# A change to a kernel

A Trainium2 kernel in raw Bass. Each change is traced through the code before it is run; then its result is given, and at the end why.

## The inputs

From the reference program:

~~~python
kernel_name = 'mk_sandwich_d2_jaxref_r4_47f5c3'
~~~

The reference program's inputs, by name, type and shape:

~~~text
L0_attn_x: float32 [8, 1024, 256]
L0_attn_W_qkv: float32 [256, 768]
L0_attn_b_qkv: float32 [768]
L0_attn_W_proj: float32 [256, 256]
L0_attn_b_proj: float32 [256]
L0_ffn_weight: float32 [256, 256]
L0_ffn_disha: float32 [64, 256]
L1_attn_ln1_g: float32 [256]
L1_attn_ln1_b: float32 [256]
L1_attn_Wq: float32 [256, 1024]
L1_attn_Wk: float32 [256, 1024]
L1_attn_Wv: float32 [256, 1024]
L1_attn_Wo: float32 [1024, 256]
L1_attn_ln2_g: float32 [256]
L1_attn_ln2_b: float32 [256]
L1_attn_Wf1: float32 [256, 1024]
L1_attn_Wf2: float32 [1024, 256]
L1_ffn_Wg: float32 [256, 8]
L1_ffn_W1: float32 [8, 256, 1024]
L1_ffn_b1: float32 [8, 1024]
L1_ffn_W2: float32 [8, 1024, 256]
L1_ffn_b2: float32 [8, 256]
~~~

## The kernel

This version passes the check below. Parts that the changes do not touch are left out, as marked.

~~~python
from contextlib import ExitStack
import concourse.bass as bass
from concourse import mybir
F32 = mybir.dt.float32
BF16 = mybir.dt.bfloat16
F32R = mybir.dt.float32r
I32 = mybir.dt.int32
U32 = mybir.dt.uint32
ALU = mybir.AluOpType
ACT = mybir.ActivationFunctionType
AX = mybir.AxisListType
P = 128
B, T, D = 8, 1024, 256
N = B * T
# ... lines 15 to 17 left out
HALF = 512
EPS = 1e-5
EPS_DEN = 1e-6
NEG = -1e30
# ... lines 22 to 28 left out
H1, DH1 = 16, 64
# ... lines 30 to 32 left out
G4 = 4
SUP = T // (G4 * P)
DV = DH1 + 1
E, HE = 8, 1024
CAP = -(-N * 2 * 105 // (E * 100))
CT = -(-CAP // P)
SLOTS = E * CT * P
# ... lines 40 to 45 left out
        self.evacuated = [sem(f"{name}_evacuated{s}") for s in range(slots)]
    def slot(self, u):
        return u % self.slots
# ... lines 49 to 52 left out
    def wait_evacuated(self, eng, b, u):
        eng.wait_ge(self.evacuated[u % self.slots], b * self.per + self.start + u // self.slots + 1)
# ... lines 55 to 59 left out
class Chain:
    def __init__(self, sem, name, per):
        self.sem, self.per, self.at = sem(name), per, 0
    def link(self, eng, b, ins):
        self.at += 1
        ins.then_inc(self.sem, 1)
        eng.wait_ge(self.sem, b * self.per + self.at)
    def mark(self, ins):
        self.at += 1
        ins.then_inc(self.sem, 1)
    def wait(self, eng, b):
        eng.wait_ge(self.sem, b * self.per + self.at)
    def done(self):
        assert self.at == self.per, (self.sem.name, self.at)
# ... lines 74 to 77 left out
def build(nc, x, W_qkv, b_qkv, W_proj, b_proj, weight, disha, g1, be1, Wq, Wk, Wv, Wo, g2, be2,
          Wf1, Wf2, Wg, W1, b1, W2, b2, out):
    x_rows = x.rearrange("b t d -> (b t) d")
# ... lines 81 to 94 stand in the diff
            constants(nc, ident, ident_bf, minus_half)
# ... lines 96 to 110 stand in the diff
        with nc.Block() as block:
            @block.gpsimd
            def _(pool):
                nc.gpsimd.memset(ident[:, :], 0.0).then_inc(made, 1)
                nc.gpsimd.memset(ident_bf[:, :], 0.0).then_inc(made, 1)
                nc.gpsimd.memset(minus_half[:, :], -0.5).then_inc(made, 1)
                pool.wait_ge(made, 3)
                for m in (ident, ident_bf):
                    nc.gpsimd.affine_select(out=m[:, :], in_=m[:, :], compare_op=ALU.not_equal,
                                            fill=1.0, base=0, pattern=[[-1, P]],
                                            channel_multiplier=1).then_inc(made, 1)
                pool.wait_ge(made, 5)
class LayerNorm:
    def __init__(self, nc, ctx, sem, name, n, calls, minus_half, on_act=False):
        self.nc, self.n, self.calls, self.minus_half = nc, n, calls, minus_half
# ... lines 126 to 186 left out
def softmax_layer(nc, ident, minus_half, x_rows, W_qkv, b_qkv, W_proj, b_proj, weight,
# ... lines 188 to 203 left out
    with ExitStack() as ctx:
        def sb(name, shape, dt=F32):
            return ctx.enter_context(nc.sbuf_tensor(name, shape, dt))
        def sem(name):
            return ctx.enter_context(nc.semaphore(name))
        psum_r = ctx.enter_context(nc.psum_tensor("a_scores", [P, 3, 2, HALF], F32))
        psum_o = ctx.enter_context(nc.psum_tensor("a_out", [P, HALF], F32))
        psum_g = ctx.enter_context(nc.psum_tensor("a_general", [P, HALF], F32))
# ... lines 212 to 225 left out
        one = sb("one", [P, 1])
# ... lines 227 to 240 left out
        made = sem("a_masks_made")
# ... lines 242 to 295 left out
            def _(pool):
                nc.gpsimd.memset(mask[:, :], 0.0).then_inc(made, 1)
                pool.wait_ge(made, 1)
                nc.gpsimd.affine_select(out=mask[:, HALF - P:HALF], in_=mask[:, HALF - P:HALF],
                                        compare_op=ALU.is_ge, fill=NEG, base=0, pattern=[[-1, P]],
                                        channel_multiplier=1).then_inc(made, 1)
                pool.wait_ge(made, 2)
                for h2 in range(2):
                    rows = slice(64 * h2 + 32, 64 * h2 + 64)
                    nc.gpsimd.memset(k_st[rows, :, :].bitcast(F32), 1.0).then_inc(made, 1)
                    pool.wait_ge(made, 3 + h2)
            @block.tensor
            def _(pe):
                pe.wait_ge(load, 16 * (8 + 8 * HB))
                for c in range(CD):
                    for o in range(CD):
                        last = nc.tensor.transpose(psum_r[:, 0, c, o * P:(o + 1) * P],
                                                   weight_sb[:, o, c * P:(c + 1) * P], ident[:, :])
                last.then_inc(turned, 1)
# ... lines 315 to 362 left out
        G = Ring(sem, "a_general", 1, PER_G)
        R = Ring(sem, "a_scores", 3, PER_R)
# ... lines 365 to 397 left out
        with nc.Block() as block:
# ... lines 399 to 767 left out
            def _(dve):
# ... lines 769 to 839 left out
                        G.wait_evacuated(dve, r, U["P", tiles[-1] // 2])
# ... lines 841 to 910 left out
                def after(b):
# ... lines 912 to 917 left out
                    for call in range(3):
                        for i in range(4):
                            tail_statistics(b, b, GU_AFTER, call, (2 * i, 2 * i + 1))
# ... lines 921 to 927 stand in the diff
    assert SUP == 2
    NGR = B * SUP
    NCH = G4 * NG
    NQK = 2 * NP
# ... lines 932 to 951 left out
    with ExitStack() as ctx:
        def sb(name, shape, dt=F32):
            return ctx.enter_context(nc.sbuf_tensor(name, shape, dt))
        def sem(name):
            return ctx.enter_context(nc.semaphore(name))
        R = 3
        psum_g = ctx.enter_context(nc.psum_tensor("l_general", [P, R, HALF], F32))
        psum_a = ctx.enter_context(nc.psum_tensor("l_scores", [P, 2, HALF], F32))
        psum_n = ctx.enter_context(nc.psum_tensor("l_num", [P, 2, HALF], F32))
        psum_u = ctx.enter_context(nc.psum_tensor("l_update", [P, HALF], F32))
# ... lines 962 to 965 left out
        wg = sb("l_wg", [P, CD, E])
        affine = sb("l_affine", [P, CD, 4])
        keep = sb("l_keep", [P, P], BF16)
# ... lines 969 to 974 stand in the diff
        kT = sb("l_kT", [P, NP, HALF])
        kt = sb("l_k", [P, G4, E1])
        v_aug = sb("l_v", [P, G4, H1, DV])
        state = sb("l_state", [P, NP, 2 * DV])
        scores = sb("l_scores_kept", [P, 2, 2, 4, P])
        den = sb("l_den", [P, 2, 4])
# ... lines 981 to 983 left out
# ... lines 984 to 989 stand in the diff
# ... lines 990 to 996 left out
        with nc.Block() as block:
            @block.gpsimd
            def _(pool):
                nc.gpsimd.memset(keep[:, :], 1.0).then_inc(made, 1)
                pool.wait_ge(made, 1)
                nc.gpsimd.affine_select(out=keep[:, :], in_=keep[:, :], compare_op=ALU.is_ge,
# ... lines 1003 to 1009 stand in the diff
                dve.wait_ge(filled, 1)
        G = Ring(sem, "l_general", R, N_ALL)
        A = Ring(sem, "l_scores", 2, NCH)
        NUM = Ring(sem, "l_num", 2, NCH)
        UP = Ring(sem, "l_update", 1, NCH)
# ... lines 1015 to 1022 stand in the diff
# ... lines 1023 to 1029 left out
        den_chain = Chain(sem, "l_den_chain", 2 * NCH)
# ... lines 1031 to 1036 left out
        def group_view(dram):
            return dram.rearrange("(g j p) d -> g p j d", p=P, j=G4)
        def of_group(view, g):
            return view[bass.ds(g, 1), :, :, :].rearrange("a p j d -> p (a j) d")
# ... lines 1041 to 1046 left out
        with nc.Block() as block:
            @block.sync
            def _(sp):
# ... lines 1050 to 1056 stand in the diff
                                 w.rearrange("(c p) n -> p c n", p=P)).then_inc(raw_loaded[n], 16)
                    if n == 0:
                        for k, vec in enumerate((g1, be1, g2, be2)):
                            sp.dma_start(affine[:, :, k], vec.rearrange("(c p) -> p c", p=P),
                                         allow_slow_non_contiguous=True).then_inc(raw_loaded[0], 16)
                for dst, w in ((wo, Wo), (wf1, Wf1), (wf2, Wf2), (wg, Wg)):
                    sp.dma_start(dst[:, :, :], w.rearrange("(c p) n -> p c n", p=P)).then_inc(load, 16)
# ... lines 1064 to 1083 stand in the diff
                    for c in range(CD):
# ... lines 1085 to 1128 left out
                def split_product(out, lhs, rhs):
                    terms = [(c, a, b) for c in range(CD)
                             for a, b in (("hi", "hi"), ("hi", "lo"), ("lo", "hi"))]
                    for k, (c, a, b) in enumerate(terms):
# ... lines 1133 to 1138 stand in the diff
                def next_v(r, g, U):
                    pe.wait_ge(lo_ready, CD * g + CD)
                    for j in range(G4):
# ... lines 1142 to 1162 left out
                def group(g, b, s, U, first, last_group):
# ... lines 1164 to 1189 left out
                    for n in range(NCH):
# ... lines 1191 to 1197 left out
                        for p2 in range(2):
# ... lines 1199 to 1202 left out
                            for h2 in range(2):
                                h4 = 2 * p2 + h2
                                last = nc.tensor.matmul(
                                    psum_n[:, NUM.slot(n), h4 * DV:(h4 + 1) * DV],
                                    scores[:, d % 2, h2, p % 4, :], v_aug[:, j, 4 * g4 + h4, :],
# ... lines 1208 to 1213 stand in the diff
                                                    kt[:, j, p * P:(p + 1) * P],
                                                    v_aug[:, j, 2 * p:2 * p + 2, :],
                                                    start=True, stop=True)
                        last.then_inc(UP.full[0], 1)
# ... lines 1218 to 1244 left out
                turn_last(NGR - 1, NGR - 1, units_after)
# ... lines 1246 to 1251 stand in the diff
                    for c in range(CD):
# ... lines 1253 to 1260 left out
                        ins.then_inc(G.evacuated[G.slot(u)], 1)
                def first_norms(g, s, call, stored=None):
                    src, dst, ready = ((x2[:, s, :, :], a3[:, s, :, :], a3_ready),
# ... lines 1264 to 1270 stand in the diff
                def next_v(r, U):
# ... lines 1272 to 1278 left out
                def group(g, b, s, U, first, last_group):
# ... lines 1280 to 1289 left out
                    for i in range(8):
# ... lines 1291 to 1293 left out
                        nc.scalar.copy(kt[:, j, half * HALF:(half + 1) * HALF],
                                       psum_g[:, G.slot(u), :]).then_inc(G.evacuated[G.slot(u)], 1)
                    for i in range(8):
# ... lines 1297 to 1303 stand in the diff
                                       ).then_inc(G.evacuated[G.slot(u)], 1)
                    if not last_group:
# ... lines 1306 to 1321 left out
            def _(pool):
# ... lines 1323 to 1328 left out
                def last_norms(g, s):
                    ln3.power(pool, g, 0)
                    pool.wait_ge(a3_normed, g + 1)
# ... lines 1332 to 1343 stand in the diff
                        nc.gpsimd.memset(state[:, :, :], 0.0).then_inc(cleared, 1)
# ... lines 1345 to 1352 left out
                low_weights(1)
# ... lines 1354 to 1359 stand in the diff
                    if k < 2:
# ... lines 1361 to 1363 left out
                def first_norms(g, b, s, part):
                    call, k = part // 3, part % 3
                    if part == 0:
                        dve.wait_ge(x2_loaded[s], b * 16 + 16)
                        chain1.at = 0
                    elif part == 3:
                        dve.wait_ge(a3_ready, g + 1)
                    src = a3 if call else x2
                    piece(ln1, dve, g, call, chain1, lambda j: src[:, s, j, :], k)
# ... lines 1373 to 1386 left out
                def high(r, g, U):
# ... lines 1388 to 1392 left out
                    for c in range(CD):
                        dve.wait_ge(diff_ready, CD * g + c + 1)
                        nc.vector.scalar_tensor_tensor(out=nT1["hi"][:, c, :], in0=whole[:, c, :],
                                                       scalar=SPLIT, in1=diff[:, c, :], op0=ALU.mult,
                                                       op1=ALU.subtract).then_inc(hi_ready, 1)
                def keep_logits(r, g, U):
# ... lines 1399 to 1407 stand in the diff
# ... lines 1408 to 1412 left out
                def add_a3(g, s, u0):
                    for i in range(2):
                        G.wait_full(dve, g, u0 + i)
                        nc.vector.tensor_tensor(a3[:, s, 2 * i:2 * i + 2, :],
# ... lines 1417 to 1419 left out
# ... lines 1420 to 1425 stand in the diff
                            last_norms(g - 1, 1 - s, LAST_NORMS.index(i))
                        u = U["QK"] + i
# ... lines 1428 to 1436 left out
                    for n in range(NCH):
# ... lines 1438 to 1440 left out
                        if n % 2 == 0 and n // 2 + 1 < NCH // 2:
                            mask_scores(g, n // 2 + 1)
# ... lines 1443 to 1450 stand in the diff
                                "p (h d) -> p h d", d=DH1),
# ... lines 1452 to 1459 stand in the diff
                            st = state[rows, 2 * g4:2 * g4 + 2, cols]
# ... lines 1461 to 1473 stand in the diff
# ... lines 1474 to 1490 left out
# ... lines 1491 to 1632 stand in the diff
    sizes = [CT // 5 + (i < CT % 5) for i in range(5)]
    GROUPS = [(sum(sizes[:i]), n) for i, n in enumerate(sizes)]
    NGR = len(GROUPS)
    NQ = 2 * NGR
    NW = 2 * CD * HE // HALF
# ... lines 1638 to 1655 left out
    with ExitStack() as ctx:
        def sb(name, shape, dt=F32):
            return ctx.enter_context(nc.sbuf_tensor(name, shape, dt))
        def sem(name):
            return ctx.enter_context(nc.semaphore(name))
# ... lines 1661 to 1667 left out
        rows = sb("e_rows", [P, 4, D])
# ... lines 1669 to 1672 left out
        w1 = {part: w[part][:, :, 0:NW // 2, :].rearrange("p s (c a) n -> p s c (a n)", c=CD)
              for part in w}
        w2 = {part: w[part][:, :, NW // 2:NW, :].rearrange("p s k (a n) -> p s (k a) n", n=D)
              for part in w}
# ... lines 1677 to 1705 left out
        with nc.Block() as block:
# ... lines 1707 to 1842 left out
            def _(dve):
# ... lines 1844 to 1903 left out
# ... lines 1904 to 1910 stand in the diff
    with ExitStack() as ctx:
        def sb(name, shape, dt=F32):
# ... lines 1913 to 1918 stand in the diff
        gathered = [sem(f"f_gathered{i}") for i in range(R)]
        x3_loaded = [sem(f"f_x3_loaded{i}") for i in range(R)]
        stored = [sem(f"f_stored{i}") for i in range(R)]
# ... lines 1922 to 1924 left out
        xv = x3_dram.rearrange("(g j p) d -> g p j d", p=P, j=XG)
        ov = out_rows.rearrange("(g j p) d -> g p j d", p=P, j=XG)
        with nc.Block() as block:
            @block.gpsimd
            def _(pool):
                def gather(g):
                    if g >= R:
# ... lines 1932 to 1941 stand in the diff
                for g in range(NG):
                    if g + 2 < NG:
                        gather(g + 2)
                    ln.power(pool, 0, g)
            @block.sync
            def _(sp):
                for g in range(NG):
                    if g >= R:
                        sp.wait_ge(stored[g % R], 16 * (g // R))
# ... lines 1951 to 1956 stand in the diff
                for s in stored:
# ... lines 1958 to 1975 stand in the diff
                    ln.wait_power(dve, 0, g)
                    for j in range(XG):
                        last = ln.apply(j, y1[:, r, j, :], y1[:, r, j, :])
                    chain.link(dve, 0, last)
                    dve.wait_ge(x3_loaded[r], 16 * (g // R + 1))
                    nc.vector.tensor_tensor(x3[:, r, :, :], x3[:, r, :, :], y1[:, r, :, :],
                                            ALU.add).then_inc(out_ready, 1)
                chain.done()
# ... lines 1984 to 2002 left out
~~~

## The check

Each version is built for the chip and then run in the instruction-level simulator with its race detector on. The run must end, and the outputs must be finite and agree with the reference within bounds. A version can fail by a data race, a semaphore race, a deadlock, NaN or inf, wrong values, a read of memory that it has not written, or a refusal by the build. The simulator fills memory that was never written with NaN and refuses most reads of bytes that still belong to an earlier tile.

## Change 1, to the kernel above

~~~diff
--- before.py
+++ after.py
@@ -81,14 +81,15 @@
     out_rows = out.rearrange("b t d -> (b t) d")
     x2_dram = nc.dram_tensor("x2_scratch", (N, D), F32).ap()
     x3_dram = nc.dram_tensor("x3_scratch", (N, D), F32).ap()
-    xf_dram = nc.dram_tensor("xf_scratch", (N, D), F32).ap()
     rows_dram = nc.dram_tensor("expert_rows_scratch", (SLOTS, D), F32).ap()
     y_dram = nc.dram_tensor("expert_out_scratch", (SLOTS + P, D), F32).ap()
     with ExitStack() as whole:
         def sb(name, shape, dt=F32):
             return whole.enter_context(nc.sbuf_tensor(name, shape, dt))
         ident = sb("ident", [P, P])
-        logits = sb("logits", [P, N // P, E])
+        gap = sb("gap", [P, N // P])
+        kept = sb("kept", [P, 2, N // P], BF16)
+        place = sb("row_of", [P, 2, N // P], I32)
         minus_half = sb("minus_half", [P, TT])
         with ExitStack() as ctx:
             ident_bf = ctx.enter_context(nc.sbuf_tensor("ident_bf", [P, P], BF16))
@@ -96,15 +97,9 @@
             softmax_layer(nc, ident, minus_half, x_rows, W_qkv, b_qkv, W_proj, b_proj,
                           weight, disha, x2_dram, rows_dram, y_dram)
         linear_layer(nc, ident, minus_half, x2_dram, g1, be1, Wq, Wk, Wv, Wo, g2, be2, Wf1, Wf2, Wg,
-                     x3_dram, xf_dram, logits)
-        with ExitStack() as ctx:
-            w1 = ctx.enter_context(nc.sbuf_tensor("w_first", [P, N // P], F32))
-            w2 = ctx.enter_context(nc.sbuf_tensor("w_second", [P, N // P], F32))
-            from1 = ctx.enter_context(nc.sbuf_tensor("from_first", [P, N // P], I32))
-            from2 = ctx.enter_context(nc.sbuf_tensor("from_second", [P, N // P], I32))
-            routing(nc, logits, xf_dram, rows_dram, w1, w2, from1, from2)
-            experts(nc, ident, rows_dram, W1, b1, W2, b2, y_dram)
-            combine(nc, minus_half, y_dram, x3_dram, w1, w2, from1, from2, out_rows)
+                     x3_dram, rows_dram, gap, kept, place)
+        experts(nc, ident, rows_dram, W1, b1, W2, b2, y_dram)
+        combine(nc, minus_half, y_dram, x3_dram, gap, kept, place, out_rows)
 def constants(nc, ident, ident_bf, minus_half):
     with ExitStack() as ctx:
         made = ctx.enter_context(nc.semaphore("c_made"))
@@ -921,7 +916,7 @@
                         summed(ln_t, b, chain_t)
                 turns(dve, turn, before, after)
 def linear_layer(nc, ident, minus_half, x2_dram, g1, be1, Wq, Wk, Wv, Wo, g2, be2, Wf1, Wf2, Wg,
-                 x3_dram, xf_dram, logits):
+                 x3_dram, rows_dram, gap, kept, place):
     NP = H1 // 2
     NG = H1 // 4
     ME = E1 // P
@@ -969,6 +964,8 @@
         x2 = sb("l_x2", [P, 2, G4, D])
         a3 = sb("l_a3", [P, 2, G4, D])
         norm = sb("l_norm", [P, G4, D])
+        with nc.sbuf_tensor("l_rows", [P, G4, D], F32) as rows:
+            pass
         nT1 = {part: sb(f"l_nT1_{part}", [P, CD, HALF], F32R) for part in ("hi", "lo")}
         nT2 = sb("l_nT2", [P, CD, HALF])
         qT = sb("l_qT", [P, NP, HALF])
@@ -984,6 +981,21 @@
         ex = o[:, :, :].rearrange("p s (a n) -> p (s a) n", n=HALF)
         whole = ex[:, 0:CD, :]
         diff = scores[:, 0, :, :, :].rearrange("p c h q -> p c (h q)")
+        ones = sb("l_ones", [P, P], BF16)
+        index = sb("l_index", [P, E])
+        lg = sb("l_logits", [P, G4, E])
+        t0 = sb("l_route", [P, 2, G4, E])
+        left = t0[:, 1, :, :]
+        best = sb("l_best", [P, 2, G4])
+        which = sb("l_which", [P, 2, G4])
+        picked = sb("l_picked", [P, 2, G4, E], BF16)
+        both = sb("l_both", [P, G4, E], BF16)
+        base = sb("l_base", [P, E])
+        one = sb("l_one", [P, 1])
+        count = lg
+        row = sb("l_row", [P, 2, G4])
+        to = sb("l_to", [P, 2, G4], I32)
+        COUNTS = 320
         load = sem("l_weights_loaded")
         raw_loaded = [sem(f"l_raw_weights_loaded{n}") for n in range(3)]
         made = sem("l_mask_made")
@@ -1003,7 +1015,12 @@
                                         fill=0.0, base=0, pattern=[[1, P]],
                                         channel_multiplier=-1).then_inc(made, 1)
                 nc.gpsimd.memset(state[:, :, :], 0.0).then_inc(made, 1)
-                pool.wait_ge(made, 3)
+                nc.gpsimd.memset(ones[:, :], 1.0).then_inc(made, 1)
+                nc.gpsimd.memset(one[:, :], 1.0).then_inc(made, 1)
+                nc.gpsimd.memset(base[:, :], -1.0).then_inc(made, 1)
+                for e in range(E):
+                    nc.gpsimd.memset(index[:, e:e + 1], float(e - E)).then_inc(made, 1)
+                pool.wait_ge(made, 6 + E)
             @block.vector
             def _(dve):
                 nc.vector.memset(v_aug[:, :, :, DH1:DV], 1.0).then_inc(filled, 1)
@@ -1015,8 +1032,17 @@
         x2_loaded = [sem(f"l_x2_loaded{i}") for i in range(2)]
         x3_ready = sem("l_x3_ready")
         xf_ready = sem("l_xf_ready")
+        rows_ready = sem("l_rows_ready")
+        picked_ready = sem("l_picked_ready")
+        counted = sem("l_counted")
+        to_ready = sem("l_to_ready")
+        scatter_begun = sem("l_scatter_begun")
+        rows_gone = sem("l_rows_gone")
+        x2_read = sem("l_x2_read")
+        scattered = [sem(f"l_scattered{k}") for k in range(2)]
+        route_chain = Chain(sem, "l_route_chain", 18)
+        COUNT_AT = 8
         x3_stored = sem("l_x3_stored")
-        xf_stored = sem("l_xf_stored")
         a3_ready = sem("l_a3_ready")
         a3_normed = sem("l_a3_normed")
         norm1_ready = sem("l_norm1_ready")
@@ -1050,7 +1076,7 @@
                 for ring in (G, A, NUM, UP):
                     ring.begin(sp)
                 sp.sem_inc(cleared, 1)
-                x2v, x3v, xfv = group_view(x2_dram), group_view(x3_dram), group_view(xf_dram)
+                x2v, x3v = group_view(x2_dram), group_view(x3_dram)
                 sp.dma_start(x2[:, 0, :, :], of_group(x2v, 0)).then_inc(x2_loaded[0], 16)
                 for n, w in enumerate((Wv, Wq, Wk)):
                     sp.dma_start(raw[n].rearrange("p (c a) n -> p c (a n)", c=CD),
@@ -1064,20 +1090,19 @@
                 def store(g, s):
                     sp.wait_ge(x3_ready, g + 1)
                     sp.dma_start(of_group(x3v, g), x2[:, s, :, :]).then_inc(x3_stored, 16)
-                    sp.wait_ge(xf_ready, g + 1)
-                    sp.dma_start(of_group(xfv, g), norm[:, :, :]).then_inc(xf_stored, 16)
                 def group(g, b, s, U, first, last):
                     if first:
                         sp.dma_start(x2[:, 1, :, :], of_group(x2v, 1)).then_inc(x2_loaded[1], 16)
                         return
                     store(g - 1, 1 - s)
                     if not last:
+                        sp.wait_ge(xf_ready, g)
+                        sp.sem_inc(x2_read, 1)
                         sp.wait_ge(x3_stored, g * 16)
                         sp.dma_start(x2[:, 1 - s, :, :], of_group(x2v, g + 1)).then_inc(x2_loaded[1 - s], 16)
                 groups(sp, group)
                 store(NGR - 1, 1)
                 sp.wait_ge(x3_stored, NGR * 16)
-                sp.wait_ge(xf_stored, NGR * 16)
             @block.tensor
             def _(pe):
                 def turn(g, u0, norm):
@@ -1133,6 +1158,18 @@
                         last = nc.tensor.matmul(out, lhs(a, c), rhs(b, c), start=(k == 0),
                                                 stop=(k == len(terms) - 1))
                     return last
+                def counts(g):
+                    pe.wait_ge(picked_ready, g + 1)
+                    flat = both[:, :, :].rearrange("p t e -> p (t e)")
+                    at = lambda t: psum_u[:, COUNTS + t * E:COUNTS + (G4 + 1) * E]
+                    nc.tensor.matmul(psum_u[:, COUNTS:COUNTS + E], keep[:, :], flat[:, 0:E],
+                                     start=True, stop=True, skip_group_check=True)
+                    for d in range(1, G4 + 1):
+                        last = nc.tensor.matmul(at(d), ones[:, :], flat[:, 0:(G4 + 1 - d) * E],
+                                                start=(d == 1), stop=True, skip_group_check=True)
+                    return nc.tensor.matmul(psum_u[:, COUNTS + E:COUNTS + G4 * E], keep[:, :],
+                                            flat[:, E:G4 * E], start=False, stop=True,
+                                            skip_group_check=True)
                 def turn_next(r, g, U):
                     pe.wait_ge(norm1_ready, g + 1)
                     turn(r, U["T1"], norm)
@@ -1208,6 +1245,8 @@
                                     start=False, stop=True, skip_group_check=True)
                         last.then_inc(NUM.full[NUM.slot(n)], 1)
                         UP.wait_free(pe, g, n)
+                        if n == COUNT_AT and not first:
+                            counts(g - 1)
                         for p2 in range(2):
                             p = 2 * g4 + p2
                             last = nc.tensor.matmul(psum_u[:, p2 * 2 * DV:(p2 + 1) * 2 * DV],
@@ -1246,6 +1285,8 @@
                 for c in range(CD):
                     G.wait_evacuated(pe, NGR - 1, units_after["T3"] + c)
                 last_logits(NGR - 1, units_after)
+                UP.wait_evacuated(pe, NGR - 1, NCH - 1)
+                counts(NGR - 1).then_inc(counted, 1)
             @block.scalar
             def _(act):
                 def turned(r, u0, nT, n):
@@ -1264,7 +1305,7 @@
                                        (a3[:, s, :, :], norm, norm1_ready))[call]
                     ln1.wait_power(act, g, call)
                     if call == 1 and stored is not None:
-                        act.wait_ge(xf_stored, stored)
+                        act.wait_ge(rows_ready, stored)
                     for j in range(G4):
                         last = ln1.apply(j, dst[:, j, :], src[:, j, :])
                     last.then_inc(ready, 1)
@@ -1297,7 +1338,7 @@
                         u = U["O"] + i
                         j, half = i // 2, i % 2
                         if not last_group and i in (0, 4):
-                            first_norms(g + 1, 1 - s, i // 4, None if first else g * 16)
+                            first_norms(g + 1, 1 - s, i // 4, None if first else g)
                         G.wait_full(act, g, u)
                         nc.scalar.copy(oT[:, 4 * half:4 * half + 4, j * P:(j + 1) * P],
                                        psum_g[:, G.slot(u), :].rearrange("p (m q) -> p m q", m=4)
@@ -1332,12 +1373,36 @@
                     nc.gpsimd.tensor_tensor(x2[:, s, :, :], x2[:, s, :, :], a3[:, s, :, :],
                                             ALU.add).then_inc(x3_ready, 1)
                     ln3.power(pool, g, 1)
+                def keep_rows(g, r, U):
+                    for u in range(U["QK"] + NQK - R, U["QK"] + NQK):
+                        G.wait_evacuated(pool, r, u)
+                    pool.wait_ge(xf_ready, g + 1)
+                    nc.gpsimd.tensor_tensor(
+                        rows[:, :, :], norm[:, :, :], one[:, :].rearrange(
+                            "p (j d) -> p j d", j=1).broadcast_to([P, G4, D]), ALU.mult
+                        ).then_inc(rows_ready, 1)
+                def scatter(g, src, copied=True):
+                    if copied:
+                        pool.wait_ge(rows_ready, g + 1)
+                    pool.wait_ge(to_ready, g + 1)
+                    pool.sem_inc(scatter_begun, 1)
+                    for j in range(G4):
+                        for k in range(2):
+                            nc.gpsimd.indirect_dma_start(
+                                out=rows_dram,
+                                out_offset=bass.IndirectOffsetOnAxis(ap=to[:, k, j:j + 1], axis=0),
+                                in_=src[:, j, :], in_offset=None,
+                                bounds_check=SLOTS - 1, oob_is_err=False).then_inc(scattered[k], 16)
                 def group(g, b, s, U, first, last_group):
                     if not first:
                         last_norms(g - 1, 1 - s)
+                        keep_rows(g - 1, g, U)
                     if not last_group:
                         for call in range(2):
                             ln1.power(pool, g + 1, call)
+                    if not first:
+                        scatter(g - 1, rows)
+                    if not last_group:
                         low(g + 1)
                     ln2.power(pool, g, 0)
                     if s == 1 and not last_group:
@@ -1354,6 +1419,9 @@
                 low_weights(2)
                 groups(pool, group)
                 last_norms(NGR - 1, 1)
+                scatter(NGR - 1, norm, copied=False)
+                for k in range(2):
+                    pool.wait_ge(scattered[k], NGR * G4 * 16)
             @block.vector
             def _(dve):
                 def piece(ln, dve, g, call, chain, tile, k):
@@ -1399,9 +1467,77 @@
                     for i in range(2):
                         u = U["L"] + i
                         G.wait_full(dve, r, u)
-                        dst = logits[:, bass.ds(g * G4 + 2 * i, 2), :]
-                        nc.vector.tensor_copy(dst, psum_g[:, G.slot(u), 0:2 * E].rearrange(
-                            "p (j e) -> p j e", j=2)).then_inc(G.evacuated[G.slot(u)], 1)
+                        nc.vector.tensor_copy(lg[:, 2 * i:2 * i + 2, :],
+                                              psum_g[:, G.slot(u), 0:2 * E].rearrange(
+                                                  "p (j e) -> p j e", j=2)).then_inc(G.evacuated[G.slot(u)], 1)
+                    G.wait_evacuated(dve, r, U["L"] + 1)
+                def over(t):
+                    return t.rearrange("p (t a) -> p t a", a=1).broadcast_to([P, G4, E])
+                ids = index[:, :].rearrange("p (a e) -> p a e", a=1).broadcast_to([P, G4, E])
+                def choose(g, step):
+                    k, t = step // 6, t0[:, 0, :, :]
+                    src = left if k else lg
+                    if step == 0:
+                        route_chain.at = 0
+                    else:
+                        route_chain.wait(dve, g)
+                    if step % 6 == 0:
+                        ins = nc.vector.tensor_reduce(best[:, k, :], src[:, :, :], AX.X, ALU.max)
+                    elif step % 6 == 1:
+                        ins = nc.vector.tensor_tensor(t, src[:, :, :], over(best[:, k, :]), ALU.is_equal)
+                    elif step % 6 == 2:
+                        ins = nc.vector.tensor_tensor(t, t, ids, ALU.mult)
+                    elif step % 6 == 3:
+                        ins = nc.vector.tensor_reduce(which[:, k, :], t, AX.X, ALU.min)
+                    elif step % 6 == 4:
+                        ins = nc.vector.tensor_tensor(picked[:, k, :, :], ids, over(which[:, k, :]),
+                                                      ALU.is_equal)
+                    elif step == 5:
+                        ins = nc.vector.scalar_tensor_tensor(out=left[:, :, :], in0=picked[:, 0, :, :],
+                                                             scalar=NEG, in1=lg[:, :, :],
+                                                             op0=ALU.mult, op1=ALU.add)
+                    else:
+                        nc.vector.tensor_tensor(gap[:, bass.ds(g * G4, G4)], best[:, 1, :],
+                                                best[:, 0, :], ALU.subtract)
+                        nc.vector.tensor_tensor(both[:, :, :], picked[:, 0, :, :], picked[:, 1, :, :],
+                                                ALU.add).then_inc(picked_ready, 1)
+                        return
+                    route_chain.mark(ins)
+                def take_counts(g):
+                    seen = psum_u[:, COUNTS:COUNTS + (G4 + 1) * E].rearrange("p (t e) -> p t e", e=E)
+                    route_chain.at = 11
+                    route_chain.mark(nc.vector.tensor_tensor(
+                        count[:, :, :], seen[:, 0:G4, :],
+                        base[:, :].rearrange("p (a e) -> p a e", a=1).broadcast_to([P, G4, E]), ALU.add))
+                    route_chain.wait(dve, g)
+                    route_chain.mark(nc.vector.tensor_tensor(base[:, :], base[:, :], seen[:, G4, :], ALU.add))
+                def locate(g, step):
+                    route_chain.wait(dve, g)
+                    tiles = bass.ds(g * G4, G4)
+                    if step == 0:
+                        ins = nc.vector.tensor_tensor(
+                            t0[:, :, :, :], picked[:, :, :, :],
+                            count[:, :, :].rearrange("p (a t) e -> p a t e", a=1).broadcast_to(
+                                [P, 2, G4, E]), ALU.mult)
+                    elif step == 1:
+                        ins = nc.vector.tensor_reduce(row[:, :, :], t0[:, :, :, :], AX.X, ALU.add)
+                    elif step == 2:
+                        ins = nc.vector.tensor_scalar(kept[:, :, tiles], row[:, :, :], float(CAP), None,
+                                                      ALU.is_lt)
+                    elif step == 3:
+                        ins = nc.vector.scalar_tensor_tensor(out=row[:, :, :], in0=which[:, :, :],
+                                                             scalar=float(CT * P), in1=row[:, :, :],
+                                                             op0=ALU.mult, op1=ALU.add)
+                    elif step == 4:
+                        ins = nc.vector.tensor_tensor(row[:, :, :], row[:, :, :], kept[:, :, tiles],
+                                                      ALU.mult)
+                    else:
+                        nc.vector.tensor_scalar(place[:, :, tiles], row[:, :, :], float(SLOTS), None,
+                                                ALU.add)
+                        nc.vector.tensor_scalar(to[:, :, :], row[:, :, :], float(SLOTS), None,
+                                                ALU.add).then_inc(to_ready, 1)
+                        return
+                    route_chain.mark(ins)
                 def mask_scores(g, d):
                     for h2 in range(2):
                         A.wait_full(dve, g, 2 * d + h2)
@@ -1420,6 +1556,8 @@
                                                 ALU.add).then_inc(G.evacuated[G.slot(u0 + i)], 1)
                     for i in range(2):
                         G.wait_evacuated(dve, g, u0 + i)
+                CHOOSE = {n: (2 * n, 2 * n + 1) for n in range(6)}
+                LOCATE = {COUNT_AT + 1 + n: (2 * n, 2 * n + 1) for n in range(3)}
                 def group(g, b, s, U, first, last_group):
                     for i in range(NQK):
                         if not first and i in LAST_NORMS:
@@ -1443,8 +1581,13 @@
                         NUM.wait_full(dve, g, n)
                         num = psum_n[:, NUM.slot(n), 0:4 * DV].rearrange("p (h d) -> p h d", d=DV)
                         den_chain.at = 2 * n
-                        den_chain.link(dve, g, nc.vector.tensor_scalar(den[:, 0, :], num[:, :, DH1],
-                                                                       EPS_DEN, None, ALU.max))
+                        den_chain.mark(nc.vector.tensor_scalar(den[:, 0, :], num[:, :, DH1],
+                                                               EPS_DEN, None, ALU.max))
+                        if not first and n in LOCATE:
+                            locate(g - 1, LOCATE[n][0])
+                        den_chain.wait(dve, g)
+                        if not first and n in CHOOSE:
+                            choose(g - 1, CHOOSE[n][0])
                         den_chain.link(dve, g, nc.vector.reciprocal(den[:, 1, :], den[:, 0, :]))
                         nc.vector.tensor_tensor(
                             o[:, j % 2, g4 * 4 * DH1:(g4 + 1) * 4 * DH1].rearrange(
@@ -1452,8 +1595,14 @@
                             num[:, :, 0:DH1],
                             den[:, 1, :].rearrange("p (h a) -> p h a", a=1).broadcast_to([P, 4, DH1]),
                             ALU.mult).then_inc(NUM.evacuated[NUM.slot(n)], 1)
+                        if not first and n in CHOOSE:
+                            choose(g - 1, CHOOSE[n][1])
+                        if not first and n in LOCATE:
+                            locate(g - 1, LOCATE[n][1])
                         NUM.wait_evacuated(dve, g, n)
                         UP.wait_full(dve, g, n)
+                        if n == COUNT_AT and not first:
+                            take_counts(g - 1)
                         up = psum_u[:, 0:4 * DV].rearrange("p (a d) -> p a d", a=2)
                         for h2 in range(2):
                             rows, cols = slice(64 * h2, 64 * h2 + 64), slice(h2 * DV, h2 * DV + DV)
@@ -1461,13 +1610,17 @@
                             last = nc.vector.tensor_tensor(st, st, up[rows, :, cols], ALU.add)
                         last.then_inc(UP.evacuated[0], 1)
                     if not last_group:
+                        if not first:
+                            for k in range(2):
+                                dve.wait_ge(scattered[k], g * G4 * 16)
+                            dve.sem_inc(rows_gone, 1)
                         high(g, g + 1, U)
                     add_a3(g, s, U["W"])
                     chain2.at = 0
                     ln2.variance(dve, g, 0, chain2, lambda j: a3[:, s, j, :])
                     ln2.wait_power(dve, g, 0)
                     if not first:
-                        dve.wait_ge(xf_stored, g * 16)
+                        dve.wait_ge(rows_ready, g)
                     for j in range(G4):
                         last = ln2.apply(j, norm[:, j, :], a3[:, s, j, :])
                     last.then_inc(norm2_ready, 1)
@@ -1491,142 +1644,12 @@
                 for part in range(8):
                     last_norms(NGR - 1, 1, part)
                 keep_logits(NGR - 1, NGR - 1, units_after)
-def routing(nc, logits, xf_dram, rows_dram, w1, w2, from1, from2):
-    NT = N // P
-    with ExitStack() as ctx:
-        def sb(name, shape, dt=F32):
-            return ctx.enter_context(nc.sbuf_tensor(name, shape, dt))
-        def sem(name):
-            return ctx.enter_context(nc.semaphore(name))
-        psum = ctx.enter_context(nc.psum_tensor("r_psum", [P, 2, HALF], F32))
-        before = sb("r_before", [P, P])
-        ones = sb("r_ones", [P, P])
-        index = sb("r_index", [P, E])
-        best = [sb("r_best", [P, NT]), sb("r_second", [P, NT])]
-        place = [sb("r_place_first", [P, NT]), sb("r_place_second", [P, NT])]
-        picked = [sb("r_picked_first", [P, NT, E]), sb("r_picked_second", [P, NT, E])]
-        left = sb("r_left", [P, NT, E])
-        t0 = sb("r_t0", [P, NT, E])
-        both = sb("r_both", [P, NT, E])
-        count = [sb("r_count0", [P, NT, E]), sb("r_count1", [P, NT, E])]
-        kept = sb("r_kept", [P, NT])
-        row = sb("r_row", [P, NT])
-        gap = sb("r_gap", [P, NT])
-        gate = [sb("r_gate_first", [P, NT]), sb("r_gate_second", [P, NT])]
-        to = [sb("r_to_first", [P, NT], I32), sb("r_to_second", [P, NT], I32)]
-        XG = 4
-        xf = sb("r_xf", [P, 4, XG, D])
-        made = sem("r_made")
-        step = sem("r_step")
-        gap_ready = sem("r_gap_ready")
-        exp_ready = sem("r_exp_ready")
-        picked_ready = sem("r_picked_ready")
-        counted = sem("r_counted")
-        to_ready = sem("r_to_ready")
-        xf_loaded = [sem(f"r_xf_loaded{i}") for i in range(4)]
-        scattered = [sem(f"r_scattered{i}") for i in range(4)]
-        def spread(t):
-            return t[:, :].rearrange("p (t a) -> p t a", a=1).broadcast_to([P, NT, E])
-        with nc.Block() as block:
-            @block.gpsimd
-            def _(pool):
-                for e in range(E):
-                    nc.gpsimd.memset(index[:, e:e + 1], float(e - E)).then_inc(made, 1)
-                nc.gpsimd.memset(ones[:, :], 1.0).then_inc(made, 1)
-                nc.gpsimd.memset(before[:, :], 1.0).then_inc(made, 1)
-                pool.wait_ge(made, E + 2)
-                nc.gpsimd.affine_select(out=before[:, :], in_=before[:, :], compare_op=ALU.is_ge,
-                                        fill=0.0, base=-1, pattern=[[1, P]],
-                                        channel_multiplier=-1).then_inc(made, 1)
-                pool.wait_ge(made, E + 3)
-                pool.wait_ge(to_ready, 1)
-                for g in range(NT // XG):
-                    pool.wait_ge(xf_loaded[g % 4], 16 * (g // 4 + 1))
-                    for j in range(XG):
-                        for k in range(2):
-                            nc.gpsimd.indirect_dma_start(
-                                out=rows_dram,
-                                out_offset=bass.IndirectOffsetOnAxis(
-                                    ap=to[k][:, g * XG + j:g * XG + j + 1], axis=0),
-                                in_=xf[:, g % 4, j, :], in_offset=None,
-                                bounds_check=SLOTS - 1, oob_is_err=False
-                            ).then_inc(scattered[g % 4], 16)
-                for i in range(4):
-                    pool.wait_ge(scattered[i], 16 * 2 * XG * (NT // XG // 4))
-            @block.sync
-            def _(sp):
-                xv = xf_dram.rearrange("(g j p) d -> g p j d", p=P, j=XG)
-                for g in range(NT // XG):
-                    if g >= 4:
-                        sp.wait_ge(scattered[g % 4], 16 * 2 * XG * (g // 4))
-                    sp.dma_start(xf[:, g % 4, :, :], xv[g]).then_inc(xf_loaded[g % 4], 16)
-            @block.tensor
-            def _(pe):
-                pe.wait_ge(made, E + 3)
-                pe.wait_ge(picked_ready, 1)
-                sel = both[:, :, :].rearrange("p t e -> p (t e)")
-                nc.tensor.matmul(psum[:, 0, 0:NT * E], before[:, :], sel, start=True, stop=True)
-                nc.tensor.matmul(psum[:, 1, 0:NT * E], ones[:, :], sel, start=True,
-                                 stop=True).then_inc(counted, 1)
-            @block.scalar
-            def _(act):
-                act.wait_ge(gap_ready, 1)
-                nc.scalar.activation(gap[:, :], gap[:, :], ACT.Exp).then_inc(exp_ready, 1)
-            @block.vector
-            def _(dve):
-                at = [0]
-                def link(ins):
-                    at[0] += 1
-                    ins.then_inc(step, 1)
-                    dve.wait_ge(step, at[0])
-                idx = index[:, :].rearrange("p (a e) -> p a e", a=1).broadcast_to([P, NT, E])
-                dve.wait_ge(made, E)
-                src = logits
-                for k in range(2):
-                    link(nc.vector.tensor_reduce(best[k][:, :], src[:, :, :], AX.X, ALU.max))
-                    link(nc.vector.tensor_tensor(t0[:, :, :], src[:, :, :], spread(best[k]), ALU.is_equal))
-                    link(nc.vector.tensor_tensor(t0[:, :, :], t0[:, :, :], idx, ALU.mult))
-                    link(nc.vector.tensor_reduce(place[k][:, :], t0[:, :, :], AX.X, ALU.min))
-                    link(nc.vector.tensor_tensor(picked[k][:, :, :], idx, spread(place[k]), ALU.is_equal))
-                    if k == 0:
-                        link(nc.vector.scalar_tensor_tensor(out=left[:, :, :], in0=picked[0][:, :, :],
-                                                            scalar=NEG, in1=logits[:, :, :],
-                                                            op0=ALU.mult, op1=ALU.add))
-                        src = left
-                nc.vector.tensor_tensor(gap[:, :], best[1][:, :], best[0][:, :],
-                                        ALU.subtract).then_inc(gap_ready, 1)
-                nc.vector.tensor_tensor(both[:, :, :], picked[0][:, :, :], picked[1][:, :, :],
-                                        ALU.add).then_inc(picked_ready, 1)
+                for step in range(12):
+                    choose(NGR - 1, step)
                 dve.wait_ge(counted, 1)
-                total = psum[:, 1, 0:NT * E].rearrange("p (t e) -> p t e", e=E)
-                within = psum[:, 0, 0:NT * E].rearrange("p (t e) -> p t e", e=E)
-                nc.vector.memset(count[0][:, 0:1, :], 0.0)
-                link(nc.vector.tensor_copy(count[0][:, 1:NT, :], total[:, 0:NT - 1, :]))
-                a, d = 0, 1
-                while d < NT:
-                    nc.vector.tensor_copy(count[1 - a][:, 0:d, :], count[a][:, 0:d, :])
-                    link(nc.vector.tensor_tensor(count[1 - a][:, d:NT, :], count[a][:, d:NT, :],
-                                                 count[a][:, 0:NT - d, :], ALU.add))
-                    a, d = 1 - a, 2 * d
-                link(nc.vector.tensor_tensor(count[a][:, :, :], count[a][:, :, :], within, ALU.add))
-                dve.wait_ge(exp_ready, 1)
-                link(nc.vector.tensor_scalar(gate[1][:, :], gap[:, :], 1.0, None, ALU.add))
-                link(nc.vector.reciprocal(gate[0][:, :], gate[1][:, :]))
-                link(nc.vector.tensor_tensor(gate[1][:, :], gate[0][:, :], gap[:, :], ALU.mult))
-                for k, (w, source) in enumerate(((w1, from1), (w2, from2))):
-                    link(nc.vector.tensor_tensor(t0[:, :, :], picked[k][:, :, :], count[a][:, :, :],
-                                                 ALU.mult))
-                    link(nc.vector.tensor_reduce(row[:, :], t0[:, :, :], AX.X, ALU.add))
-                    link(nc.vector.tensor_scalar(kept[:, :], row[:, :], float(CAP), None, ALU.is_lt))
-                    link(nc.vector.scalar_tensor_tensor(out=row[:, :], in0=place[k][:, :],
-                                                        scalar=float(CT * P), in1=row[:, :],
-                                                        op0=ALU.mult, op1=ALU.add))
-                    link(nc.vector.tensor_tensor(row[:, :], row[:, :], kept[:, :], ALU.mult))
-                    nc.vector.tensor_scalar(source[:, :], row[:, :], float(SLOTS), None, ALU.add)
-                    ins = nc.vector.tensor_scalar(to[k][:, :], row[:, :], float(SLOTS), None, ALU.add)
-                    link(ins)
-                    link(nc.vector.tensor_tensor(w[:, :], gate[k][:, :], kept[:, :], ALU.mult))
-                dve.sem_inc(to_ready, 1)
+                take_counts(NGR - 1)
+                for step in range(6):
+                    locate(NGR - 1, step)
 def experts(nc, ident, rows_dram, W1, b1, W2, b2, y_dram):
     MH = HE // P
     TURN = E // 2
@@ -1904,7 +1927,7 @@
                 for k in range(NW):
                     low(0, None, k - NW, ("W", 0, k))
                 turns(dve, turn)
-def combine(nc, minus_half, y_dram, x3_dram, w1, w2, from1, from2, out_rows):
+def combine(nc, minus_half, y_dram, x3_dram, gap, kept, place, out_rows):
     XG = 4
     NG = N // P // XG
     R = 4
@@ -1913,6 +1936,10 @@
             return ctx.enter_context(nc.sbuf_tensor(name, shape, dt))
         def sem(name):
             return ctx.enter_context(nc.semaphore(name))
+        gate = sb("f_gate", [P, 2, N // P])
+        w = sb("f_weight", [P, 2, N // P])
+        exp_ready = sem("f_exp_ready")
+        step = sem("f_gate_step")
         y1 = sb("f_y_first", [P, R, XG, D])
         y2 = sb("f_y_second", [P, R, XG, D])
         x3 = sb("f_x3", [P, R, XG, D])
@@ -1932,10 +1959,10 @@
                         pool.wait_ge(out_ready, g - R + 1)
                     for j in range(XG):
                         t = g * XG + j
-                        for dst, idx in ((y1, from1), (y2, from2)):
+                        for k, dst in enumerate((y1, y2)):
                             nc.gpsimd.indirect_dma_start(
                                 out=dst[:, g % R, j, :], out_offset=None, in_=y_dram,
-                                in_offset=bass.IndirectOffsetOnAxis(ap=idx[:, t:t + 1], axis=0)
+                                in_offset=bass.IndirectOffsetOnAxis(ap=place[:, k, t:t + 1], axis=0)
                             ).then_inc(gathered[g % R], 16)
                 gather(0)
                 gather(1)
@@ -1951,6 +1978,7 @@
                     sp.dma_start(x3[:, g % R, :, :], xv[g]).then_inc(x3_loaded[g % R], 16)
             @block.scalar
             def _(act):
+                nc.scalar.activation(gap[:, :], gap[:, :], ACT.Exp).then_inc(exp_ready, 1)
                 for g in range(NG):
                     act.wait_ge(out_ready, g + 1)
                     act.dma_start(ov[g], x3[:, g % R, :, :]).then_inc(stored[g % R], 16)
@@ -1958,18 +1986,27 @@
                     act.wait_ge(s, 16 * (NG // R))
             @block.vector
             def _(dve):
+                dve.wait_ge(exp_ready, 1)
+                nc.vector.tensor_scalar(gate[:, 1, :], gap[:, :], 1.0, None, ALU.add).then_inc(step, 1)
+                dve.wait_ge(step, 1)
+                nc.vector.reciprocal(gate[:, 0, :], gate[:, 1, :]).then_inc(step, 1)
+                dve.wait_ge(step, 2)
+                nc.vector.tensor_tensor(gate[:, 1, :], gate[:, 0, :], gap[:, :], ALU.mult).then_inc(step, 1)
+                dve.wait_ge(step, 3)
+                nc.vector.tensor_tensor(w[:, :, :], gate[:, :, :], kept[:, :, :], ALU.mult).then_inc(step, 1)
+                dve.wait_ge(step, 4)
                 for g in range(NG):
                     r = g % R
                     dve.wait_ge(gathered[r], 32 * XG * (g // R + 1))
                     for j in range(XG):
                         t = g * XG + j
-                        last = nc.vector.tensor_scalar(y1[:, r, j, :], y1[:, r, j, :], w1[:, t:t + 1],
+                        last = nc.vector.tensor_scalar(y1[:, r, j, :], y1[:, r, j, :], w[:, 0, t:t + 1],
                                                        None, ALU.mult)
                     chain.link(dve, 0, last)
                     for j in range(XG):
                         t = g * XG + j
                         last = nc.vector.scalar_tensor_tensor(
-                            out=y1[:, r, j, :], in0=y2[:, r, j, :], scalar=w2[:, t:t + 1],
+                            out=y1[:, r, j, :], in0=y2[:, r, j, :], scalar=w[:, 1, t:t + 1],
                             in1=y1[:, r, j, :], op0=ALU.mult, op1=ALU.add)
                     chain.link(dve, 0, last)
                     ln.variance(dve, 0, g, chain, lambda j: y1[:, r, j, :])
~~~

### Trace

1. The diff, hunk by hunk.
- `build`: `logits`, `xf_dram` and `routing` go; `gap`, `kept` (BF16) and `place` (I32) come.
- `linear_layer` buffers: `l_rows` is opened and closed before `nT1`; small route tiles are added, with `count = lg` and `left = t0[:, 1]`.
- Setup: `ones`, `one`, `base` and `index` memsets; `made` goes to `6 + E`.
- Semaphores: `rows_ready`, `picked_ready`, `counted`, `to_ready`, `scattered[2]`, a chain of 18, and three that are only incremented.
- SP: the xf store goes; an `xf_ready` wait comes before the x2 reload.
- PE: `counts` in `psum_u` columns 320 to 359.
- ACT: waits `rows_ready` in place of `xf_stored`.
- Pool: `keep_rows`, `scatter`.
- DVE: `choose`, `take_counts`, `locate`, and a `scattered` wait before `high`.
- `combine`: gates computed from `gap` and `kept`.

2. Space and setup. `logits` took 64*8*4 = 2048 bytes per partition. The new whole-kernel tiles take 256 + 256 + 512 = 1024, and the new `l_` tiles roughly 1.3 KB with `rows` overlaid. Growth is small. `made` counts 1 + 1 + 1 + 3 + 8 = 14 = `6 + E`.

3. Where does `rows` live? It is 4*256*4 = 4096 bytes and is released before `nT1["hi"]`, which is 2*512*4 = 4096 bytes. With stack allocation they are the same bytes. Can a write to `rows` hit `hi` while PE reads it? `keep_rows` waits for the last R = 3 QK units to be evacuated in group g. The printed reader `next_v` fills V for the coming group before that group's QK, and matmuls complete in program order by the Trainium skill's TensorE page. The producers of the `kt` units lie in left-out lines, so their operand cannot be read here.

4. Can `high` overwrite `rows` while a scatter reads it? Group g issues `scatter(g - 1, rows)`, four DMAs for each k, so each `scattered[k]` reaches g*4*16. At g = 1 the wait is 64, at g = 7 it is 448, at g = 14 it is 896. Each is the full total. The next scatter needs `to_ready` g + 1, which DVE raises only in group g + 1, so no later increment can help meet it. Group 15 runs no `high`. The chain DVE, PE, evacuation, Pool then orders the next `keep_rows` write.

5. `norm`. Pool reads it after `xf_ready` g and raises `rows_ready` to g. ACT in group g waits g before call 1 overwrites it, and DVE waits g before `ln2.apply`. The first group skips both. The final scatter reads `norm` directly: `to_ready` 16 depends on logits computed from that norm, and nothing printed writes `norm` afterwards. The x2 reload is covered by `sp.wait_ge(xf_ready, g)` and `x3_stored`.

6. Route chain. `choose` steps 0 to 10 mark 11 times; step 11 waits 11 and raises `picked_ready`. `take_counts` marks 12, waits, marks 13. `locate` steps 0 to 4 mark 14 to 18. The constant 18 holds, and b = g - 1 gives multiples from 0. Steps run at n = 0..5, counts at n = 8, locate at n = 9..11. `den_chain.mark` followed later by `wait` retains its value 2n + 1, because only `route_chain` is touched between.

7. `lg` and `count` share bytes. `take_counts` writes after step 5, the last logits read, and `locate` step 0 reads them before the next group's `keep_logits`. In `keep_logits` only the second copy is waited for; the first precedes it on DVE, which is a strict FIFO by the TensorE page. The call's place inside the group is left out.

8. Counts in PSUM. The first matmul writes 320:328. At d = 1, start clears the bank's bits and writes 328:360, leaving 320:328 data intact, as the PSUM page says that only bits are cleared. At d = 2, 3, 4 it adds to 336:360, 344:360 and 352:360. The last adds `keep` times tiles 1..3 to 328:352. Block t holds all earlier totals plus the inclusive prefix, and block 4 the total. Base -1 turns inclusive counts into positions. The update columns 0:260 do not overlap 320:360.

9. Is that bank shared unsafely? `UP.wait_free` at n = 8 precedes `counts`; `UP.full` follows the update matmuls; DVE reads `seen` after `UP.wait_full` and before its `UP.evacuated`. At the end PE waits `UP.wait_evacuated(pe, NGR - 1, NCH - 1)`, and DVE waits `counted`. Each tensor_tensor has one PSUM input, which is legal.

10. Deadlock? At n = 8 PE needs `picked_ready` g, raised at n = 5 after NUM 5, issued earlier. Pool blocks on `to_ready` g before `low(g + 1)`. DVE needs `low` only after the n loop, and `to_ready` comes at n = 11. The `ln1.power` calls precede the scatter. `keep_rows` waits on QK units, which need ln3 powers and the add that raises `x3_ready`, already issued by `last_norms`. No cycle shows.

11. `to` in the last groups. `scatter(14)` runs in group 15, where the `scattered` wait is skipped, and `locate(15, 5)` rewrites `to` afterwards. Are the offsets still being read? Pool next issues `ln2.power(pool, g, 0)`, and DVE waits for that power. The GPSIMD page says that two Q7 cores generate SWDGE descriptors, that a core starts its next instruction after finishing its share, and that completion needs all eight cores. The offsets go into the descriptors, so their reads should precede that completion. If the detector holds the offset read open until `scattered`, this pair is unordered; that is the remaining risk. In groups 1 to 14 the `scattered` wait covers `to`.

12. Values. `which` is e - 8; `row` = position + (e - 8)*CT*P, and adding SLOTS gives e*2176 + position. A dropped token gives SLOTS = 17408, above `bounds_check`, so nothing is scattered. That row exists in `y_dram`. CAP = 2151 is below 2176. BF16 holds 0 and 1 exactly. `left` excludes the first choice through NEG.

13. `combine`. Exp signals `exp_ready` before DVE reads `gap`; each gate step waits for the preceding one. w[0] = 1/(1 + exp gap), w[1] = that times exp gap, both times `kept`, the same quantities as before.

14. Weighing. Counts, overlays and semaphores agree on every printed line. The riskiest new access is the rewrite of `to` behind `scatter(14)`, closed by `ln2.power` behind the scatters on Pool and DVE's wait for it; next is `rows` over `nT1["hi"]`, closed by the QK evacuation and `scattered` waits. The forecast is a pass, with a data race as the main alternative.

Verdict before the run: it passes the check (chance of passing: 66 in 100).

### Result

The version failed with a data race.

~~~text
RaceCondition: Single-core race (core 0)
WRITE(l_to) without proper synchronization with prior op READ(l_to) that updates l_scattered0 to 912, but this WRITE only waited on l_scattered0 >= 896.
Prior Instruction I-12114 :  PL DMACopy out=[dt.float32@expert_rows_scratch_set:[[256, 17408], [1, 256]]] in=[dt.float32@l_rows_set:[[1024, 128], [1, 256]], dt.int32@l_to_set:[[8, 128], [1, 1]], R[Pool_val_17407_12112]] queue=qPoolDynamic mode=Copy oob_is_err=False cce_op=AluOpType.bypass single_packet=False ant_dge_precooked=False  update:S[l_scattered0]+=16
Current Instruction I-14236 : DVE TensorScalarPtr out=[dt.int32@l_to_set:[[8, 128], [1, 8]]] in=[dt.float32@l_row_set:[[8, 128], [1, 8]], 17408] op0=AluOpType.add reverse0=False op1=AluOpType.bypass reverse1=False apply_transpose=False is_tensor_scalar_addr=False is_scalar_tensor_tensor=False is_tensor_tensor_scan=False negate_second_output=False  update:S[l_to_ready]++1
~~~

## Trying a fix

Step 11's remaining risk is real. I-12114 is a `scatter(14, rows)` DMA: 912 = 896 + 16. I-14236 is `locate(15, 5)` rewriting `to`, with only group 14's 896 waited. The tail needs 15 * 64 = 960 on both `scattered` semaphores, since `k` covers both halves of `to`.

~~~diff
--- before.py
+++ after.py
@@ -1649,4 +1649,6 @@
                 dve.wait_ge(counted, 1)
                 take_counts(NGR - 1)
+                for k in range(2):
+                    dve.wait_ge(scattered[k], (NGR - 1) * G4 * 16)
                 for step in range(6):
                     locate(NGR - 1, step)
~~~

Both waits reach 960 once `scatter(14, rows)` has landed, and Pool issues it before `ln2.power` of group 15, so no deadlock follows. The increments of `scatter(15)` need `to_ready` 16, which DVE raises only after these waits, so they race with none. In earlier groups the wait before `high` already covers `to`. The race sits almost at the end of `linear_layer`; the remaining risk is a fault hidden in `combine` or in the values. Chance of passing: 85 in 100.

The patched version passed the check.

The run confirms that the wait removes the reported race and that no other fault showed; it was not run on a chip. The patch cures the fault with a true completion order. Only the last step of `locate` rewrites `to`, so the same waits just before that step would suffice; placed before the first, they also order the earlier steps behind `scatter(14)`. The printed code shows no other place to mend.

## Why change 1 failed

By the message, the read of an indirect DMA's offsets counts as open until that DMA's own completion increment; the later `ln2.power` on Pool does not close it. A chip is less clear: Q7 cores build the descriptors and DVE waits for the later `ln2.power`, so the offsets were likely consumed by then. Before the change, `routing` wrote each `to[k]` once, before `to_ready` let any scatter start.

The trace in hindsight. Step 11 found the exact pair and named the condition under which it fails, but leaned on "their reads should precede that completion". That inference from Q7 instruction order was given more weight than the DMA's completion semaphore, which the Trainium skill's DMA page calls the ordering a kernel author has. The printed code showed the gap: the wait sits under `if not last_group`, so no DVE wait covered `scatter(14)`. Step 14 went wrong: it called the pair "closed by `ln2.power`", though step 11 had left it as a risk, and it said that the semaphores "agree on every printed line".

A smaller slip: step 2's "roughly 1.3 KB" recounts to 1028 bytes for the new tiles, without padding.

To carry over. When a tile that a DMA reads, as data or as the offsets of an indirect DMA, is rewritten, compare the last completion wait that is ordered before the rewrite, on whichever engine it stands, with the semaphore total of the last DMA that reads the old contents, above all in code after a loop whose wait is skipped on the last trip. An argument from later compute on the issuing engine does not replace that wait for the checker.
